# A change to a kernel

A Trainium2 kernel in Tile. Each change is traced through the code before it is run; then its result is given, and at the end why.

## The inputs

From the reference program:

~~~python
kernel_name = 'mk_prb_d1_jaxref_r4_a31bfd'
_drawn_inputs = setup_inputs
def setup_inputs(seed: int=0):
    np.random.seed(seed)
    _w = jnp.asarray
    def _L0_attn_setup():
        import jax, jax.numpy as jnp
        import numpy as np
        import math
        B, L, D_MODEL = (2, 512, 256)
        NUM_HEADS = 16
        FEATURE_DIM = 16
        HEAD_DIM = D_MODEL // NUM_HEADS
        EPS = 1e-12
        def taylor_exp(x):
            d = x.shape[-1]
            r2 = math.sqrt(2.0)
            rd = math.sqrt(d)
            rrd = math.sqrt(rd)
            x2 = (x[..., :, None] * x[..., None, :]).reshape(*x.shape[:-1], d * d) / r2
            ones = jnp.ones_like(x[..., :1])
            return jnp.concatenate([ones, x / rrd, x2 / rd], axis=-1)
        key = jax.random.key(seed)
        k0, k1, k2, k3, k4 = jax.random.split(key, 5)
        hidden_states = jax.random.normal(k0, (B, L, D_MODEL), dtype=jnp.float32)
        s = 1.0 / math.sqrt(D_MODEL)
        Wq = jax.random.normal(k1, (FEATURE_DIM * NUM_HEADS, D_MODEL), dtype=jnp.float32) * s
        Wk = jax.random.normal(k2, (FEATURE_DIM * NUM_HEADS, D_MODEL), dtype=jnp.float32) * s
        Wv = jax.random.normal(k3, (NUM_HEADS * HEAD_DIM, D_MODEL), dtype=jnp.float32) * s
        Wo = jax.random.normal(k4, (D_MODEL, NUM_HEADS * HEAD_DIM), dtype=jnp.float32) * s
        return {'hidden_states': hidden_states, 'Wq': Wq, 'Wk': Wk, 'Wv': Wv, 'Wo': Wo}
    _L0_attn_in = _L0_attn_setup()
    def _L0_ffn_setup():
        import jax, jax.numpy as jnp
        import numpy as np
        E = 8
        TOP_K = 2
        DIM = 256
        HID = 512
        key = jax.random.key(seed)
        k1, k2, k3, k4, k5 = jax.random.split(key, 5)
        s = 0.02
        x = jax.random.normal(k1, (2, 512, DIM), dtype=jnp.float32)
        Wg = jax.random.normal(k2, (DIM, E), dtype=jnp.float32) * s
        W1 = jax.random.normal(k3, (E, DIM, HID), dtype=jnp.float32) * s
        W2 = jax.random.normal(k4, (E, DIM, HID), dtype=jnp.float32) * s
        W3 = jax.random.normal(k5, (E, HID, DIM), dtype=jnp.float32) * s
        return {'x': x, 'Wg': Wg, 'W1': W1, 'W2': W2, 'W3': W3}
    _L0_ffn_in = _L0_ffn_setup()
    _d = {'L0_attn_hidden_states': _L0_attn_in['hidden_states'], 'L0_attn_Wq': _L0_attn_in['Wq'], 'L0_attn_Wk': _L0_attn_in['Wk'], 'L0_attn_Wv': _L0_attn_in['Wv'], 'L0_attn_Wo': _L0_attn_in['Wo'], 'L0_ffn_Wg': _L0_ffn_in['Wg'], 'L0_ffn_W1': _L0_ffn_in['W1'], 'L0_ffn_W2': _L0_ffn_in['W2'], 'L0_ffn_W3': _L0_ffn_in['W3']}
    _x0 = _d['L0_attn_hidden_states']
    _d['L0_attn_hidden_states'] = jax.random.normal(jax.random.fold_in(jax.random.key(seed), 1), (8, 512, 256), dtype=_x0.dtype)
    del _x0
    return _d
def setup_inputs(seed=0):
    import zlib
    import numpy as np
    out = dict(_drawn_inputs(seed))
    spreads = {}
    factors = {'L0_ffn_Wg': 3.884, 'L0_ffn_W1': 3.387, 'L0_ffn_W2': 3.356, 'L0_ffn_W3': 3.354}
    for name, (base, spread) in spreads.items():
        noise = np.random.default_rng([zlib.crc32(name.encode()), seed]).standard_normal(out[name].shape)
        drawn = base * np.exp(spread * noise) if base else spread * noise
        out[name] = jnp.asarray(drawn.astype(out[name].dtype))
    for name, factor in factors.items():
        out[name] = (out[name] * factor).astype(out[name].dtype)
    return out
~~~

## The kernel

This version passes the check below. Parts that the changes do not touch are left out, as marked.

~~~python
from contextlib import ExitStack
import concourse.bass as bass
import concourse.tile as tile
from concourse import mybir
from concourse.masks import make_identity
from concourse._compat import with_exitstack
F32 = mybir.dt.float32
FR = mybir.dt.float32r
BF = mybir.dt.bfloat16
I32 = mybir.dt.int32
AF = mybir.ActivationFunctionType
ALU = mybir.AluOpType
AX = mybir.AxisListType
PSUM = bass.MemoryType.PSUM
B, L, D = 8, 512, 256
NH, HD = 16, 16
NT = B * L
NTILE = NT // 128
E, HID = 8, 512
GRP = (384, 384, 352)
GMAX = max(GRP)
CAP = sum(GRP)
LEAD = 2
FRONT = 12
MIDS = 20
LATE = 1
HL = 5
POOLX = 1
VW = NH * (HD + 1) + 16
EPS_LN = 1e-5
EPS_DEN = 1e-12
@with_exitstack
def kernel_body(
# ... lines 34 to 43 left out
    w3: bass.AP,
    out: bass.AP,
    cap: int = CAP,
):
    nc = tc.nc
    ngrp = len(GRP)
    nslot = E * cap
    nrows = nslot + 128
    NPAD = (nslot - 2 * NT) // 128
    xf = x.rearrange("b l c -> (b l) c")
    of = out.rearrange("b l c -> (b l) c")
    qd = tc.dram_tile([B, 2, 2, HD, 8, L], F32, name="qd")
    kd = tc.dram_tile([B, 2, HD, 2, 8, L], F32, name="kd")
    xtd = tc.dram_tile([B, 128, 2, L], F32, name="xtd")
    yd = tc.dram_tile([B, 4, 128, L], F32, name="yd")
    zd = tc.dram_tile([B, NH, L], F32, name="zd")
    xa = tc.dram_tile([NT, D], F32, name="xa")
    xs = tc.dram_tile([nslot, D], F32, name="xs")
    ys = tc.dram_tile([nrows, D], F32, name="ys")
    wvd = tc.dram_tile([NTILE, 128, E], F32, name="wvd")
    const = ctx.enter_context(tc.tile_pool(name="const", bufs=1))
    work = ctx.enter_context(ExitStack())
    att = work.enter_context(tc.tile_pool(name="att", bufs=2))
    ps = work.enter_context(tc.tile_pool(name="ps", bufs=2, space=PSUM))
    def ps_sc():
        return ps.tile([128, 512], F32, tag="sc", name="sc", bufs=4)
    def ps_av():
        return ps.tile([128, 512], F32, tag="av", name="av", bufs=2)
    def ps_ms():
        return ps.tile([128, 512], F32, tag="ms", name="ms", bufs=2)
    ident = const.tile([128, 128], F32, name="ident")
    make_identity(nc, ident)
    mask = const.tile([128, 128], F32, name="mask")
    nc.gpsimd.memset(mask, 1.0)
    nc.gpsimd.affine_select(
        mask, mask, pattern=[[1, 128]], compare_op=ALU.is_ge, fill=0.0, base=0, channel_multiplier=-1
    )
    tri = const.tile([128, 128], BF, name="tri")
    ones = const.tile([128, 128], BF, name="ones")
    nc.gpsimd.memset(ones, 1.0)
    rowm = const.tile([128, 1], F32, name="rowm")
    nc.vector.tensor_reduce(rowm, ident[:, 16:128:32], AX.X, ALU.add)
    dcon = const.tile([128, B, 4], F32, name="dcon")
    for i in range(4):
        nc.gpsimd.memset(dcon[:, :, i : i + 1], 128.0 * i + 2.0 * EPS_DEN)
    nc.vector.tensor_scalar(dcon, dcon, rowm, None, ALU.mult)
    trash_i = const.tile([128, 1], I32, name="trash_i")
    nc.gpsimd.iota(trash_i, pattern=[[0, 1]], base=nslot, channel_multiplier=1)
    trash = const.tile([128, 1], F32, name="trash")
    nc.vector.tensor_copy(trash, trash_i)
    ew = const.tile([128, E], F32, name="ew")
    for e in range(E):
        nc.gpsimd.memset(ew[:, e : e + 1], float(E - e))
    zero = const.tile([128, D], F32, name="zero")
    nc.gpsimd.memset(zero, 0.0)
    pad_i = const.tile([128, NPAD], I32, name="pad_i")
    nc.gpsimd.iota(pad_i, pattern=[[128, NPAD]], base=0, channel_multiplier=1)
    padk = const.tile([128, NPAD], F32, name="padk")
    nc.vector.tensor_copy(padk, pad_i)
    def proj_w(name):
        return const.tile([128, 2, D], FR, name=name)
# ... lines 105 to 108 left out
    vts = [const.tile([128, 4, VW], F32, name=f"vt{i}") for i in range(2)]
    for vt in vts:
        nc.gpsimd.memset(vt, 1.0)
    carry = const.tile([128, 4, B, 4], F32, name="carry")
    wsel = const.tile([128, NTILE, 2], F32, name="wsel")
    loc = const.tile([128, NTILE, 2], I32, name="loc")
    locs = const.tile([128, NTILE, 2], I32, name="locs")
    plocs = const.tile([128, NPAD], I32, name="plocs")
    flag = const.tile([128, 1], I32, name="flag")
    def layernorm(pool, xt, n):
        st = pool.tile([128, n, 6], F32, tag="st", name="st")
        mv = pool.tile([128, n, 2], F32, tag="mv", name="mv")
        for t in range(n):
            nc.vector.bn_stats(st[:, t, :], xt[:, t, :])
        for t in range(n):
            nc.vector.bn_aggr(mv[:, t, :], st[:, t, :])
        ve = pool.tile([128, n], F32, tag="ve", name="ve")
        nc.vector.tensor_scalar(ve, mv[:, :, 1], EPS_LN, None, ALU.add)
        r0 = pool.tile([128, n], F32, tag="r0", name="r0")
        nc.scalar.activation(r0, ve, AF.Sqrt)
        nc.vector.reciprocal(r0, r0)
        t0 = pool.tile([128, n], F32, tag="t0", name="t0")
        nc.vector.tensor_tensor(t0, r0, r0, ALU.mult)
        nc.vector.tensor_tensor(t0, t0, ve, ALU.mult)
        nc.vector.tensor_scalar(t0, t0, -0.5, 1.5, ALU.mult, ALU.add)
        nc.vector.tensor_tensor(r0, r0, t0, ALU.mult)
        nc.vector.scalar_tensor_tensor(t0, mv[:, :, 0], -1.0, r0, ALU.mult, ALU.mult)
        for t in range(n):
            if t % 2 == 0:
                nc.scalar.activation(
                    xt[:, t, :],
                    xt[:, t, :],
                    AF.Identity,
                    bias=t0[:, t : t + 1],
                    scale=r0[:, t : t + 1],
                )
            else:
                nc.vector.tensor_scalar(
                    xt[:, t, :],
                    xt[:, t, :],
                    r0[:, t : t + 1],
                    t0[:, t : t + 1],
                    ALU.mult,
                    ALU.add,
                )
    def split(hi, lo, src):
        nc.scalar.copy(hi, src)
        nc.vector.tensor_tensor(lo, src, hi.bitcast(F32), ALU.subtract)
    def mm3(acc, pairs):
        n = len(pairs)
        for i, (l, r) in enumerate(pairs):
            nc.tensor.matmul(acc, lhsT=l, rhs=r, start=i == 0, stop=i == n - 1)
    p0 = ExitStack()
    p0p = p0.enter_context(tc.tile_pool(name="p0", bufs=2))
    p0x = p0.enter_context(tc.tile_pool(name="p0x", bufs=1))
    xn = p0x.tile([128, NTILE, D], F32, name="xn")
    trif = p0p.tile([128, 128], F32, name="trif", bufs=1)
    nc.vector.tensor_tensor(trif, mask, ident, ALU.subtract)
    nc.vector.tensor_copy(tri, trif)
    def load_x(b):
        nc.sync.dma_start(
            xn[:, 4 * b : 4 * b + 4, :], x[b].rearrange("(t p) c -> p t c", p=128)
        )
    def load_split(src, rows, cols, hi, lo, name):
        raw = p0p.tile([128, rows, cols], F32, tag="wraw", name=name, bufs=1)
        nc.sync.dma_start(raw, src.rearrange("(k p) o -> p k o", p=128))
        nc.gpsimd.tensor_copy(hi, raw)
        nc.gpsimd.tensor_tensor(lo, raw, hi.bitcast(F32), ALU.subtract)
        return raw
    wgf = p0p.tile([128, 2, 32], F32, name="wgf", bufs=1)
    nc.gpsimd.memset(wgf, 0.0)
    wvp = p0p.tile([128, 2, 4, 128], F32, name="wvp", bufs=1)
    load_x(0)
    load_x(1)
    nc.sync.dma_start(wgf[:, :, :E], wg.rearrange("(k p) o -> p k o", p=128))
    for b in range(2, B):
        load_x(b)
    nc.sync.dma_start(ys[nslot:nrows], zero)
    wv_raw = load_split(wvT, 2, D, wvh, wvl, "wv_raw")
    nc.gpsimd.memset(wvp, 0.0)
    for k in range(2):
        nc.gpsimd.tensor_copy(
            wvp[:, k].rearrange("p g (r s) -> p (g r) s", s=32)[:, :, :HD],
            wv_raw[:, k].rearrange("p (h d) -> p h d", d=HD),
# ... lines 193 to 196 left out
    lg = p0p.tile([128, NTILE, E], F32, name="lg", bufs=1)
    xT = p0p.tile([128, B, 2, L], F32, name="xT", bufs=1)
    xsum = p0p.tile([128, 2, B, 4], F32, name="xsum", bufs=1)
    nc.gpsimd.memset(xsum, 0.0)
    def p0_logits(b):
# ... lines 202 to 208 left out
        pl = ps_av()
# ... lines 210 to 218 left out
        lt = p0p.tile([128, 128], F32, tag="lt", name="lt")
        nc.vector.tensor_copy(lt, pl[:, :128])
        nc.tensor.transpose(pl[:, 128:256], lt, ident)
        nc.vector.tensor_copy(
            lg[:, 4 * b : 4 * b + 4, :],
            pl[:, 128:256].rearrange("p (t e) -> p t e", e=32)[:, :, :E],
        )
        nc.sync.dma_start(xtd[b], xT[:, b])
    def rt(name, shape, dt=F32):
        return p0p.tile(shape, dt, name=name, tag=name, bufs=1)
    S3 = [128, NTILE, E]
    M = [rt("M1", S3), rt("M2", S3)]
    v = [rt("v1", [128, NTILE]), rt("v2", [128, NTILE])]
    sel = rt("sel", [128, NTILE + 1, E], BF)
    nc.vector.memset(sel[:, NTILE, :], 0.0)
    esel = rt("esel", [128, NTILE, 2])
    def bc_e(t, n):
        return t.unsqueeze(2).to_broadcast([128, n, E])
    def bc_t(t, n):
        return t.unsqueeze(1).to_broadcast([128, n, E])
    def choose(t0, t1):
        n = t1 - t0
        ts = slice(t0, t1)
        tmp = rt("tmp", [128, n, E])
        tmx = rt("tmx", [128, n])
        lg2 = rt("lg2", [128, n, E])
        for s in range(2):
            cur = lg[:, ts, :] if s == 0 else lg2
            vs, ms = v[s][:, ts], M[s][:, ts, :]
            nc.vector.tensor_reduce(vs, cur, AX.X, ALU.max)
            nc.vector.tensor_tensor(tmp, cur, bc_e(vs, n), ALU.is_equal)
            nc.vector.tensor_tensor(tmp, tmp, bc_t(ew, n), ALU.mult)
            nc.vector.tensor_reduce(tmx, tmp, AX.X, ALU.max)
            nc.vector.tensor_tensor(ms, tmp, bc_e(tmx, n), ALU.is_equal)
            nc.vector.tensor_scalar(
                esel[:, ts, s], tmx, -float(cap), float(E * cap), ALU.mult, ALU.add
            )
            if s == 0:
                nc.vector.scalar_tensor_tensor(lg2, ms, -3.0e38, cur, ALU.mult, ALU.add)
        nc.vector.tensor_tensor(sel[:, ts, :], M[0][:, ts, :], M[1][:, ts, :], ALU.add)
    def route():
        n = (NTILE + 1) * E
        pr = ps_av()
        nc.tensor.matmul(
            pr[:, :n], lhsT=tri, rhs=sel.rearrange("p t e -> p (t e)"), start=True, stop=False
        )
        for t in range(NTILE):
# ... lines 266 to 275 left out
        cnt = rt("cnt", [128, E])
# ... lines 277 to 283 left out
        cur, nxt = ex2
# ... lines 285 to 308 left out
        over = rt("over", [128, NTILE, 2])
        slot = rt("slot", [128, NTILE, 2])
# ... lines 311 to 319 left out
        nc.vector.tensor_copy(locs, fs3)
        def scatter(ap, row):
            ins = nc.gpsimd.indirect_dma_start(
                out=xs,
                out_offset=bass.IndirectOffsetOnAxis(ap=ap, axis=0),
                in_=row,
                in_offset=None,
            ).ins
            tc.declare_no_dep(ins, group="dispatch", reason="slots are distinct")
            tc.add_to_no_dep_group("dispatch", ins)
        for t in range(NTILE):
            for s in range(2):
                scatter(locs[:, t, s : s + 1], xn[:, t, :])
        pl = rt("pl_", [128, NPAD])
        free_slot(pl, padk, NPAD, "plt")
        nc.vector.tensor_copy(plocs, pl)
        for q in range(NPAD):
            scatter(plocs[:, q : q + 1], zero)
        tr = rt("tr", [128, NTILE, 2])
        nc.vector.tensor_scalar(tr, slot, -1.0, trash, ALU.mult, ALU.add)
        nc.vector.tensor_tensor(tr, tr, over, ALU.mult)
        nc.vector.tensor_tensor(tr, tr, slot, ALU.add)
        nc.vector.tensor_copy(loc, tr)
        wt = rt("wt", [128, NTILE, 2])
        ex = rt("ex", [128, NTILE])
        nc.vector.tensor_tensor(ex, v[1], v[0], ALU.subtract)
        nc.scalar.activation(ex, ex, AF.Exp)
        nc.vector.tensor_scalar(wt[:, :, 0], ex, 1.0, None, ALU.add)
        nc.vector.reciprocal(wt[:, :, 0], wt[:, :, 0])
        nc.vector.tensor_tensor(wt[:, :, 1], ex, wt[:, :, 0], ALU.mult)
        nc.vector.tensor_tensor(over, over, wt, ALU.mult)
        nc.vector.tensor_tensor(wsel, wt, over, ALU.subtract)
        wov = rt("wov", S3)
        nc.vector.tensor_tensor(tmp, M[0], bc_e(over[:, :, 0], NTILE), ALU.mult)
        nc.vector.tensor_tensor(wov, M[1], bc_e(over[:, :, 1], NTILE), ALU.mult)
        nc.vector.tensor_tensor(wov, wov, tmp, ALU.add)
        nc.sync.dma_start(wvd.rearrange("t p e -> p t e"), wov)
        fl = rt("fl", [128, 1])
        nc.vector.tensor_reduce(fl, tot, AX.X, ALU.max)
        nc.vector.tensor_scalar(fl, fl, float(cap), float(NTILE), ALU.is_gt, ALU.mult)
        nc.vector.tensor_copy(flag, fl)
    front = [True]
    side = [False]
    def hl_tile(name):
        return att.tile([128, 2, L], FR, tag="hl", name=name, bufs=HL)
    def project_units(b):
        if front[0]:
            xt = xT[:, b]
        else:
            xt = att.tile([128, 2, L], F32, tag="xr", name="xt", bufs=2)
            nc.sync.dma_start(xt, xtd[b])
        yield
        xh, xl = hl_tile("xh"), hl_tile("xl")
        nc.scalar.copy(xh, xt)
        eng = nc.gpsimd if b < POOLX else nc.vector
        eng.tensor_tensor(xl, xt, xh.bitcast(F32), ALU.subtract)
        for t in range(4):
            pv = ps_ms()[:, :D]
            tk = slice(128 * t, 128 * t + 128)
            mm3(
                pv,
                [
                    (a[:, k, tk], w[:, k, :])
                    for k in range(2)
                    for a, w in ((xh, wvh), (xh, wvl), (xl, wvh))
                ],
            )
            nc.scalar.copy(
                vts[b % 2][:, t, : NH * (HD + 1)].rearrange("p (h s) -> p h s", s=HD + 1)[:, :, :HD],
                pv.rearrange("p (h d) -> p h d", d=HD),
            )
        yield
        for wh, wl, dst, isq in ((wqh, wql, qd, True), (wkh, wkl, kd, False)):
            for j in range(2):
                pq = ps_sc()
                cs = slice(128 * j, 128 * j + 128)
                mm3(
                    pq,
                    [
                        (w[:, k, cs], a[:, k, :])
                        for k in range(2)
                        for w, a in ((wh, xh), (wh, xl), (wl, xh))
                    ],
                )
                qs = hl_tile("qs")
                split(qs[:, 0, :], qs[:, 1, :], pq)
                if isq:
                    nc.sync.dma_start(
                        dst[b, j].rearrange("a d p n -> (d p) a n"), qs.bitcast(F32)
                    )
                else:
                    for a in range(2):
                        nc.sync.dma_start(dst[b, j, :, a], qs[:, a, :].bitcast(F32))
            yield
    def att_groups(b):
        vt = vts[b % 2]
        for g in range(4):
            qt = att.tile([128, 2 * L], FR, tag="qt", name="qt", bufs=2)
            kt = att.tile([128, 2 * L], FR, tag="kt", name="kt", bufs=2)
# ... lines 419 to 433 left out
            for blocks in ((0,), (1,), (2, 3)):
                w = 384 if blocks[0] else 512
                A = att.tile(
# ... lines 437 to 480 left out
            av = att.tile([128, 4, 128], F32, tag="avs", name="avs")
            nc.vector.tensor_tensor(
                av,
                pav.rearrange("p (i n) -> p i n", n=128),
                carry[:, g, b, :].unsqueeze(2).to_broadcast([128, 4, 128]),
                ALU.add,
            )
            nc.sync.dma_start(yd[b, g], av.rearrange("p i n -> p (i n)"))
            yield
    def att_finish(b, finish):
        den = att.tile([128, 64], F32, tag="den", name="den")
        yh4 = yd[b].rearrange("g (r s) n -> (g r) s n", s=32)
        nc.sync.dma_start(den, yh4[:, HD, :].rearrange("h (q n) -> h q n", n=64))
        nc.vector.reciprocal(den, den)
        nc.sync.dma_start(zd[b].rearrange("h (q n) -> (h q) n", n=64), den)
        yn = att.tile([128, 2, L], F32, tag="yn", name="yn", bufs=1)
        zn = att.tile([128, 2, L], F32, tag="zn", name="zn", bufs=1)
        for f in range(2):
            nc.sync.dma_start(yn[:, f], yh4[8 * f : 8 * f + 8, :HD, :])
            nc.sync.dma_start(
                zn[:, f], zd[b, 8 * f : 8 * f + 8, :].unsqueeze(1).to_broadcast([8, HD, L])
            )
        yield
        yh, yl = hl_tile("yh"), hl_tile("yl")
        for f in range(2):
            if side[0]:
                nc.gpsimd.tensor_tensor(yn[:, f], yn[:, f], zn[:, f], ALU.mult)
                nc.gpsimd.tensor_copy(yh[:, f], yn[:, f])
                nc.gpsimd.tensor_tensor(yl[:, f], yn[:, f], yh[:, f].bitcast(F32), ALU.subtract)
            else:
                nc.vector.tensor_tensor(yn[:, f], yn[:, f], zn[:, f], ALU.mult)
                split(yh[:, f], yl[:, f], yn[:, f])
        yield
        xr = att.tile([128, 4, D], F32, tag="xr", name="xr", bufs=2)
        nc.sync.dma_start(xr, x[b].rearrange("(t p) c -> p t c", p=128))
        for t in range(4):
            tk = slice(128 * t, 128 * t + 128)
            po = ps_ms()[:, :D]
            mm3(
                po,
                [
                    (a[:, f, tk], w[:, f, :])
                    for f in range(2)
                    for a, w in ((yh, woh), (yh, wol), (yl, woh))
                ],
            )
            nc.vector.tensor_tensor(xr[:, t, :], po, xr[:, t, :], ALU.add)
        finish(b, xr)
        yield
    def attend(finishes):
        for _ in project_units(0):
            yield
        before = iter(())
        for b in range(B):
            nxt = project_units(b + 1) if b + 1 < B else iter(())
            for _ in att_groups(b):
                next(before, None)
                next(nxt, None)
                yield
            before = att_finish(b, finishes[b])
        for _ in before:
            yield
    def store_attention(b, xr):
        nc.sync.dma_start(xa[L * b : L * b + L].rearrange("(t p) c -> p t c", p=128), xr)
    def p0_carry(b0, b1):
        for b in range(b0, b1):
            nc.vector.tensor_reduce(
                xsum[:, :, b, 1:4],
                xT[:, b, :, : 3 * 128].rearrange("p k (i n) -> p k i n", n=128),
                AX.X,
                ALU.add,
            )
        bs = slice(b0, b1)
        for i in range(2):
            nc.vector.tensor_tensor(
                xsum[:, :, bs, i + 2], xsum[:, :, bs, i + 2], xsum[:, :, bs, i + 1], ALU.add
            )
        pc = ps_ms()
        n = 4 * (b1 - b0)
        for g in range(4):
            for k in range(2):
                nc.tensor.matmul(
                    pc[:, n * g : n * g + n],
                    lhsT=wvp[:, k, g, :],
                    rhs=xsum[:, k, bs].rearrange("p b i -> p (b i)"),
                    start=k == 0,
                    stop=k == 1,
                )
        nc.vector.tensor_tensor(
            carry[:, :, bs, :].rearrange("p g b i -> p g (b i)"),
            pc[:, : 4 * n].rearrange("p (g s) -> p g s", g=4),
            dcon[:, bs].rearrange("p b i -> p (b i)").unsqueeze(1).to_broadcast([128, 4, n]),
            ALU.add,
        )
    finishes = {}
    stream = attend(finishes)
    steps = 0
    def advance(n):
        nonlocal steps
        while steps < n:
            next(stream)
            steps += 1
    for b in range(B):
        if b < 2 or b % 2 == 0:
            n = 4 if b < 2 else 8
            layernorm(p0p, xn[:, 4 * b : 4 * b + n, :], n)
        p0_logits(b)
        if b % 2:
            choose(4 * b - 4, 4 * b + 4)
        if b == LEAD:
            advance(4)
    route()
    p0_carry(0, B)
    for b in range(B - LATE):
        finishes[b] = store_attention
    advance(FRONT)
    front[0] = False
    p0.close()
    moes = ExitStack()
    moe = moes.enter_context(tc.tile_pool(name="moe", bufs=2))
    def weights(e):
        res = []
        for src, k, cols in ((w1[e], 2, HID), (w2[e], 2, HID), (w3[e], 4, D)):
            raw = moe.tile([128, 1024], F32, tag="raw", name="raw", bufs=2)
            nc.sync.dma_start(
                raw.rearrange("p (k o) -> p k o", k=k), src.rearrange("(k p) o -> p k o", p=128)
            )
            hi = moe.tile([128, 1024], FR, tag="whi", name="whi", bufs=5)
            lo = moe.tile([128, 1024], FR, tag="wlo", name="wlo", bufs=5)
            nc.vector.tensor_copy(hi, raw)
            nc.gpsimd.tensor_tensor(lo, raw, hi.bitcast(F32), ALU.subtract)
            res.append(
                (hi.rearrange("p (k o) -> p k o", k=k), lo.rearrange("p (k o) -> p k o", k=k))
            )
        return res
    def runs(gi):
        full, rest = GRP[gi] // 128, GRP[gi] % 128
        return [(0, full, 128)] + ([(full, full + 1, rest)] if rest else [])
    def fetch(e, gi):
        base = e * cap + sum(GRP[:gi])
        xr = moe.tile([128, 3, D], F32, tag="xsr", name="xsr")
        for t0, t1, p in runs(gi):
            nc.sync.dma_start(
                xr[:p, t0:t1, :],
                xs[base + 128 * t0 : base + 128 * t0 + p * (t1 - t0)].rearrange(
                    "(t p) c -> p t c", p=p
                ),
            )
        return xr
    def transposed(gi, xr):
        n = GRP[gi]
        xh = moe.tile([128, 2, GMAX], FR, tag="xsh", name="xsh")
        xl = moe.tile([128, 2, GMAX], FR, tag="xsl", name="xsl")
        for k in range(2):
            pt = ps_ms()
            for t in range(3):
                p = min(128, n - 128 * t)
                nc.tensor.transpose(
                    pt[:, 128 * t : 128 * t + p],
                    xr[:p, t, 128 * k : 128 * k + 128],
                    ident[:p, :p],
                )
            split(xh[:, k, :n], xl[:, k, :n], pt[:, :n])
        return xh, xl
    def gated(gi, ws, xhl):
        n = GRP[gi]
        (w1h, w1l), (w2h, w2l), _ = ws
        xh, xl = xhl
        ph = moe.tile([128, 4, GMAX], FR, tag="ph", name="ph")
        pl = moe.tile([128, 4, GMAX], FR, tag="pl", name="pl")
        for m in range(4):
            cs = slice(128 * m, 128 * m + 128)
            acc = []
            for wh, wl in ((w1h, w1l), (w2h, w2l)):
                pp = ps_sc()[:, :n]
                mm3(
                    pp,
                    [
                        (w[:, k, cs], a[:, k, :n])
                        for k in range(2)
                        for w, a in ((wh, xh), (wh, xl), (wl, xh))
                    ],
                )
                acc.append(pp)
            sh = moe.tile([128, GMAX], F32, tag="sh", name="sh")[:, :n]
            nc.scalar.activation(sh, acc[0], AF.Silu)
            nc.vector.tensor_tensor(sh, acc[1], sh, ALU.mult)
            nc.scalar.copy(ph[:, m, :n], sh)
            nc.gpsimd.tensor_tensor(pl[:, m, :n], sh, ph[:, m, :n].bitcast(F32), ALU.subtract)
        return ph, pl
    def project(e, gi, ws, phl):
        w3h, w3l = ws[2]
        ph, pl = phl
        base = e * cap + sum(GRP[:gi])
        yo = moe.tile([128, 3, D], F32, tag="yo", name="yo", bufs=1)
        for t in range(3):
            p = min(128, GRP[gi] - 128 * t)
            tk = slice(128 * t, 128 * t + p)
            py = ps_ms()[:p, :D]
            mm3(
                py,
                [
                    (a[:, m, tk], w[:, m, :])
                    for m in range(4)
                    for a, w in ((ph, w3h), (ph, w3l), (pl, w3h))
                ],
            )
            nc.scalar.copy(yo[:p, t, :], py)
        for t0, t1, p in runs(gi):
            nc.sync.dma_start(
                ys[base + 128 * t0 : base + 128 * t0 + p * (t1 - t0)].rearrange(
                    "(t p) c -> p t c", p=p
                ),
                yo[:p, t0:t1, :],
            )
    def experts():
        units = [(e, gi) for e in range(E) for gi in range(ngrp)]
        n = len(units)
        W = {0: weights(0)}
        X = {0: fetch(*units[0]), 1: fetch(*units[1])}
        T = {0: transposed(0, X.pop(0))}
        prev = None
        for i, (e, gi) in enumerate(units):
            if i + 2 < n:
                X[i + 2] = fetch(*units[i + 2])
            cur = (e, gi, W[e], gated(gi, W[e], T.pop(i)))
            if gi == 0 and e + 1 < E:
                W[e + 1] = weights(e + 1)
            if i + 1 < n:
                T[i + 1] = transposed(units[i + 1][1], X.pop(i + 1))
            if prev is not None:
                project(*prev)
            prev = cur
            yield
        project(*prev)
        yield
    def run(*gens):
        for g in gens:
            for _ in g:
                pass
    nunit = E * ngrp
    side[0] = True
    for i, _ in enumerate(experts()):
        advance(FRONT + min(MIDS, (i + 1) * MIDS // nunit))
    moes.close()
    side[0] = False
    cmb = work.enter_context(tc.tile_pool(name="cmb", bufs=2))
    yg = {}
    def gather(b):
        for t in range(4 * b, 4 * b + 4):
            for s in range(2):
                g = cmb.tile([128, D], F32, tag="yg", name="yg", bufs=48)
                nc.gpsimd.indirect_dma_start(
                    out=g,
                    out_offset=None,
                    in_=ys,
                    in_offset=bass.IndirectOffsetOnAxis(ap=loc[:, t, s : s + 1], axis=0),
                )
                yg[t, s] = g
    def add_experts(b, xr):
        for t in range(4):
            for s in range(2):
                nc.vector.scalar_tensor_tensor(
                    xr[:, t, :],
                    yg.pop((4 * b + t, s)),
                    wsel[:, 4 * b + t, s : s + 1],
                    xr[:, t, :],
                    ALU.mult,
                    ALU.add,
                )
            yield
        nc.sync.dma_start(of[L * b : L * b + L].rearrange("(t p) c -> p t c", p=128), xr)
    def combine(b, xr):
        run(add_experts(b, xr))
    def combine_stored(batches):
        for b in batches:
            xr = cmb.tile([128, 4, D], F32, tag="cx", name="cx", bufs=3)
            nc.sync.dma_start(xr, xa[L * b : L * b + L].rearrange("(t p) c -> p t c", p=128))
            yield from add_experts(b, xr)
    for b in range(B):
        gather(b)
    for b in range(B - LATE, B):
        finishes[b] = combine
    rest = combine_stored(range(B - LATE))
    left = 4 * B + 7 - steps
    for i in range(left):
        for _ in range(-(-4 * (B - LATE) // left)):
            next(rest, None)
        advance(steps + 1)
    run(rest)
    work.close()
    op = ctx.enter_context(tc.tile_pool(name="op", bufs=2))
    ops = ctx.enter_context(tc.tile_pool(name="ops", bufs=2, space=PSUM))
    nt = nc.values_load(flag[0:1, 0:1], min_val=0, max_val=NTILE)
    with tc.For_i(0, nt, 1) as it:
        rows = bass.ds(it * 128, 128)
        xt = op.tile([128, 1, D], F32, name="oxt")
        nc.sync.dma_start(xt[:, 0, :], xf[rows, :])
        wo_ = op.tile([128, E], F32, name="owv")
        nc.sync.dma_start(wo_, wvd[bass.ds(it, 1), :, :].rearrange("t p e -> p (t e)"))
        acc = op.tile([128, D], F32, name="oacc")
        nc.sync.dma_start(acc, of[rows, :])
        layernorm(op, xt, 1)
        xT = op.tile([128, 2, 128], F32, name="oxT")
        pt = ops.tile([128, 2, 128], F32, tag="opt", name="opt")
# ... lines 786 to 788 left out
        for e in range(E):
            wt = []
            for src, k, cols in ((w1[e], 2, HID), (w2[e], 2, HID), (w3[e], 4, D)):
                w = op.tile([128, k, cols], F32, tag=f"ow{len(wt)}", name="ow")
                nc.sync.dma_start(w, src.rearrange("(k p) o -> p k o", p=128))
                wt.append(w)
            po = op.tile([128, 4, 128], F32, tag="opo", name="opo")
            for m in range(4):
                pp = []
                for w in wt[:2]:
                    q = ops.tile([128, 128], F32, tag="oph", name="oph", bufs=4)
# ... lines 800 to 810 left out
            py = ops.tile([128, D], F32, tag="opy", name="opy")
            for m in range(4):
                nc.tensor.matmul(
                    py, lhsT=po[:, m, :], rhs=wt[2][:, m, :], start=m == 0, stop=m == 3
                )
            nc.vector.scalar_tensor_tensor(
                acc, py, wo_[:, e : e + 1], acc, ALU.mult, ALU.add
            )
        nc.sync.dma_start(of[rows, :], acc)
def kernel(**inputs):
    import numpy as np
    import concourse.bacc as bacc
    from concourse.bass_utils import run_bass_kernel_spmd
    a = {k: np.asarray(v) for k, v in inputs.items()}
    def heads(w):
        return w.T.reshape(D, 8, 2, HD).transpose(0, 2, 3, 1).reshape(D, D)
# ... lines 827 to 839 left out
    for name, arr in data.items():
        arr = np.ascontiguousarray(arr)
        arrays[f"in_{name}"] = arr
        args.append(
            nc.dram_tensor(f"in_{name}", arr.shape, mybir.dt.from_np(arr.dtype), kind="ExternalInput").ap()
        )
    o = nc.dram_tensor("out_0", (B, L, D), F32, kind="ExternalOutput").ap()
    with tile.TileContext(nc, schedule_with_timeline_sim=True) as tc:
        kernel_body(tc, *args, o)
    r = run_bass_kernel_spmd(nc, [arrays], core_ids=[0])
    return r.results[0]["out_0"]
~~~

## The check

Each version is built for the chip and then run in the instruction-level simulator with its race detector on. The run must end, and the outputs must be finite and agree with the reference within bounds. A version can fail by a data race, a semaphore race, a deadlock, NaN or inf, wrong values, a read of memory that it has not written, or a refusal by the build. The simulator fills memory that was never written with NaN and refuses most reads of bytes that still belong to an earlier tile. Tile gives a tile its slot at its first write; tiles of one tag take their slots in the order in which the code first writes them, while other ready work may be reordered; a deadlock over slots is found when the kernel is built.

## Change 1, to the kernel above

~~~diff
--- before.py
+++ after.py
@@ -21,11 +21,14 @@
 GMAX = max(GRP)
 CAP = sum(GRP)
 LEAD = 2
-FRONT = 12
-MIDS = 20
-LATE = 1
+FRONT = 13
+TAILU = 2
+XTS = 2
+QS = 'ss'
 HL = 5
+YB = 1
 POOLX = 1
+XW = D + 1 + E
 VW = NH * (HD + 1) + 16
 EPS_LN = 1e-5
 EPS_DEN = 1e-12
@@ -47,20 +50,17 @@
 ):
     nc = tc.nc
     ngrp = len(GRP)
+    WQ, XQ = (nc.scalar if c == 'a' else nc.sync for c in QS)
     nslot = E * cap
-    nrows = nslot + 128
     NPAD = (nslot - 2 * NT) // 128
     xf = x.rearrange("b l c -> (b l) c")
-    of = out.rearrange("b l c -> (b l) c")
     qd = tc.dram_tile([B, 2, 2, HD, 8, L], F32, name="qd")
     kd = tc.dram_tile([B, 2, HD, 2, 8, L], F32, name="kd")
     xtd = tc.dram_tile([B, 128, 2, L], F32, name="xtd")
     yd = tc.dram_tile([B, 4, 128, L], F32, name="yd")
     zd = tc.dram_tile([B, NH, L], F32, name="zd")
-    xa = tc.dram_tile([NT, D], F32, name="xa")
-    xs = tc.dram_tile([nslot, D], F32, name="xs")
-    ys = tc.dram_tile([nrows, D], F32, name="ys")
-    wvd = tc.dram_tile([NTILE, 128, E], F32, name="wvd")
+    xs = tc.dram_tile([nslot, XW], F32, name="xs")
+    wvd = tc.dram_tile([128, NTILE, E], F32, name="wvd")
     const = ctx.enter_context(tc.tile_pool(name="const", bufs=1))
     work = ctx.enter_context(ExitStack())
     att = work.enter_context(tc.tile_pool(name="att", bufs=2))
@@ -88,13 +88,13 @@
         nc.gpsimd.memset(dcon[:, :, i : i + 1], 128.0 * i + 2.0 * EPS_DEN)
     nc.vector.tensor_scalar(dcon, dcon, rowm, None, ALU.mult)
     trash_i = const.tile([128, 1], I32, name="trash_i")
-    nc.gpsimd.iota(trash_i, pattern=[[0, 1]], base=nslot, channel_multiplier=1)
+    nc.gpsimd.iota(trash_i, pattern=[[0, 1]], base=NT, channel_multiplier=1)
     trash = const.tile([128, 1], F32, name="trash")
     nc.vector.tensor_copy(trash, trash_i)
     ew = const.tile([128, E], F32, name="ew")
     for e in range(E):
         nc.gpsimd.memset(ew[:, e : e + 1], float(E - e))
-    zero = const.tile([128, D], F32, name="zero")
+    zero = const.tile([128, XW], F32, name="zero")
     nc.gpsimd.memset(zero, 0.0)
     pad_i = const.tile([128, NPAD], I32, name="pad_i")
     nc.gpsimd.iota(pad_i, pattern=[[128, NPAD]], base=0, channel_multiplier=1)
@@ -110,10 +110,11 @@
     for vt in vts:
         nc.gpsimd.memset(vt, 1.0)
     carry = const.tile([128, 4, B, 4], F32, name="carry")
-    wsel = const.tile([128, NTILE, 2], F32, name="wsel")
-    loc = const.tile([128, NTILE, 2], I32, name="loc")
-    locs = const.tile([128, NTILE, 2], I32, name="locs")
-    plocs = const.tile([128, NPAD], I32, name="plocs")
+    pos_i = const.tile([128, 3 * ngrp], I32, name="pos_i")
+    nc.gpsimd.iota(pos_i, pattern=[[128, 3 * ngrp]], base=0, channel_multiplier=1)
+    posl = const.tile([128, 3 * ngrp], F32, name="posl")
+    nc.vector.tensor_copy(posl, pos_i)
+    pads = const.tile([128, E, 3 * ngrp], F32, name="pads")
     flag = const.tile([128, 1], I32, name="flag")
     def layernorm(pool, xt, n):
         st = pool.tile([128, n, 6], F32, tag="st", name="st")
@@ -161,13 +162,18 @@
     p0 = ExitStack()
     p0p = p0.enter_context(tc.tile_pool(name="p0", bufs=2))
     p0x = p0.enter_context(tc.tile_pool(name="p0x", bufs=1))
-    xn = p0x.tile([128, NTILE, D], F32, name="xn")
+    xn = p0x.tile([128, NTILE, XW], F32, name="xn")
+    locs = p0x.tile([128, NTILE, 2], I32, name="locs")
+    plocs = p0x.tile([128, NPAD], I32, name="plocs")
+    tok_i = p0p.tile([128, NTILE], I32, name="tok_i", bufs=1)
+    nc.gpsimd.iota(tok_i, pattern=[[128, NTILE]], base=0, channel_multiplier=1)
+    nc.vector.tensor_copy(xn[:, :, D], tok_i)
     trif = p0p.tile([128, 128], F32, name="trif", bufs=1)
     nc.vector.tensor_tensor(trif, mask, ident, ALU.subtract)
     nc.vector.tensor_copy(tri, trif)
     def load_x(b):
         nc.sync.dma_start(
-            xn[:, 4 * b : 4 * b + 4, :], x[b].rearrange("(t p) c -> p t c", p=128)
+            xn[:, 4 * b : 4 * b + 4, :D], x[b].rearrange("(t p) c -> p t c", p=128)
         )
     def load_split(src, rows, cols, hi, lo, name):
         raw = p0p.tile([128, rows, cols], F32, tag="wraw", name=name, bufs=1)
@@ -183,7 +189,9 @@
     nc.sync.dma_start(wgf[:, :, :E], wg.rearrange("(k p) o -> p k o", p=128))
     for b in range(2, B):
         load_x(b)
-    nc.sync.dma_start(ys[nslot:nrows], zero)
+    nc.sync.dma_start(out[NT:], zero[:, :D])
+    for b in range(B):
+        nc.sync.dma_start(out[L * b : L * b + L], x[b])
     wv_raw = load_split(wvT, 2, D, wvh, wvl, "wv_raw")
     nc.gpsimd.memset(wvp, 0.0)
     for k in range(2):
@@ -223,7 +231,8 @@
             lg[:, 4 * b : 4 * b + 4, :],
             pl[:, 128:256].rearrange("p (t e) -> p t e", e=32)[:, :, :E],
         )
-        nc.sync.dma_start(xtd[b], xT[:, b])
+        if b >= XTS:
+            nc.sync.dma_start(xtd[b], xT[:, b])
     def rt(name, shape, dt=F32):
         return p0p.tile(shape, dt, name=name, tag=name, bufs=1)
     S3 = [128, NTILE, E]
@@ -257,6 +266,18 @@
                 nc.vector.scalar_tensor_tensor(lg2, ms, -3.0e38, cur, ALU.mult, ALU.add)
         nc.vector.tensor_tensor(sel[:, ts, :], M[0][:, ts, :], M[1][:, ts, :], ALU.add)
     def route():
+        wt = rt("wt", [128, NTILE, 2])
+        ex = rt("ex", [128, NTILE])
+        nc.vector.tensor_tensor(ex, v[1], v[0], ALU.subtract)
+        nc.scalar.activation(ex, ex, AF.Exp)
+        nc.vector.tensor_scalar(wt[:, :, 0], ex, 1.0, None, ALU.add)
+        nc.vector.reciprocal(wt[:, :, 0], wt[:, :, 0])
+        nc.vector.tensor_tensor(wt[:, :, 1], ex, wt[:, :, 0], ALU.mult)
+        wrow = xn[:, :, D + 1 :]
+        wtmp = rt("tmpr", S3)
+        nc.vector.tensor_tensor(wrow, M[0], bc_e(wt[:, :, 0], NTILE), ALU.mult)
+        nc.vector.tensor_tensor(wtmp, M[1], bc_e(wt[:, :, 1], NTILE), ALU.mult)
+        nc.vector.tensor_tensor(wrow, wrow, wtmp, ALU.add)
         n = (NTILE + 1) * E
         pr = ps_av()
         nc.tensor.matmul(
@@ -335,35 +356,25 @@
         nc.vector.tensor_copy(plocs, pl)
         for q in range(NPAD):
             scatter(plocs[:, q : q + 1], zero)
-        tr = rt("tr", [128, NTILE, 2])
-        nc.vector.tensor_scalar(tr, slot, -1.0, trash, ALU.mult, ALU.add)
-        nc.vector.tensor_tensor(tr, tr, over, ALU.mult)
-        nc.vector.tensor_tensor(tr, tr, slot, ALU.add)
-        nc.vector.tensor_copy(loc, tr)
-        wt = rt("wt", [128, NTILE, 2])
-        ex = rt("ex", [128, NTILE])
-        nc.vector.tensor_tensor(ex, v[1], v[0], ALU.subtract)
-        nc.scalar.activation(ex, ex, AF.Exp)
-        nc.vector.tensor_scalar(wt[:, :, 0], ex, 1.0, None, ALU.add)
-        nc.vector.reciprocal(wt[:, :, 0], wt[:, :, 0])
-        nc.vector.tensor_tensor(wt[:, :, 1], ex, wt[:, :, 0], ALU.mult)
+        for e in range(E):
+            nc.vector.tensor_scalar(
+                pads[:, e], posl, cnt[:, e : e + 1], trash, ALU.is_ge, ALU.mult
+            )
         nc.vector.tensor_tensor(over, over, wt, ALU.mult)
-        nc.vector.tensor_tensor(wsel, wt, over, ALU.subtract)
         wov = rt("wov", S3)
         nc.vector.tensor_tensor(tmp, M[0], bc_e(over[:, :, 0], NTILE), ALU.mult)
         nc.vector.tensor_tensor(wov, M[1], bc_e(over[:, :, 1], NTILE), ALU.mult)
         nc.vector.tensor_tensor(wov, wov, tmp, ALU.add)
-        nc.sync.dma_start(wvd.rearrange("t p e -> p t e"), wov)
+        nc.sync.dma_start(wvd, wov)
         fl = rt("fl", [128, 1])
         nc.vector.tensor_reduce(fl, tot, AX.X, ALU.max)
         nc.vector.tensor_scalar(fl, fl, float(cap), float(NTILE), ALU.is_gt, ALU.mult)
         nc.vector.tensor_copy(flag, fl)
-    front = [True]
     side = [False]
     def hl_tile(name):
         return att.tile([128, 2, L], FR, tag="hl", name=name, bufs=HL)
     def project_units(b):
-        if front[0]:
+        if b < XTS:
             xt = xT[:, b]
         else:
             xt = att.tile([128, 2, L], F32, tag="xr", name="xt", bufs=2)
@@ -487,7 +498,7 @@
             )
             nc.sync.dma_start(yd[b, g], av.rearrange("p i n -> p (i n)"))
             yield
-    def att_finish(b, finish):
+    def att_finish(b):
         den = att.tile([128, 64], F32, tag="den", name="den")
         yh4 = yd[b].rearrange("g (r s) n -> (g r) s n", s=32)
         nc.sync.dma_start(den, yh4[:, HD, :].rearrange("h (q n) -> h q n", n=64))
@@ -512,7 +523,6 @@
                 split(yh[:, f], yl[:, f], yn[:, f])
         yield
         xr = att.tile([128, 4, D], F32, tag="xr", name="xr", bufs=2)
-        nc.sync.dma_start(xr, x[b].rearrange("(t p) c -> p t c", p=128))
         for t in range(4):
             tk = slice(128 * t, 128 * t + 128)
             po = ps_ms()[:, :D]
@@ -524,24 +534,29 @@
                     for a, w in ((yh, woh), (yh, wol), (yl, woh))
                 ],
             )
-            nc.vector.tensor_tensor(xr[:, t, :], po, xr[:, t, :], ALU.add)
-        finish(b, xr)
+            nc.vector.tensor_copy(xr[:, t, :], po)
+        nc.gpsimd.dma_start(
+            out[L * b : L * b + L].rearrange("(t p) c -> p t c", p=128), xr, accum_op=ALU.add
+        )
         yield
-    def attend(finishes):
-        for _ in project_units(0):
+    def attend():
+        nxt = project_units(0)
+        for _ in nxt:
             yield
         before = iter(())
+        nxt = project_units(1)
+        next(nxt)
         for b in range(B):
-            nxt = project_units(b + 1) if b + 1 < B else iter(())
-            for _ in att_groups(b):
+            for g, _ in enumerate(att_groups(b)):
                 next(before, None)
                 next(nxt, None)
+                if g == 3 and b + 2 < B:
+                    nxt = project_units(b + 2)
+                    next(nxt)
                 yield
-            before = att_finish(b, finishes[b])
+            before = att_finish(b)
         for _ in before:
             yield
-    def store_attention(b, xr):
-        nc.sync.dma_start(xa[L * b : L * b + L].rearrange("(t p) c -> p t c", p=128), xr)
     def p0_carry(b0, b1):
         for b in range(b0, b1):
             nc.vector.tensor_reduce(
@@ -572,8 +587,7 @@
             dcon[:, bs].rearrange("p b i -> p (b i)").unsqueeze(1).to_broadcast([128, 4, n]),
             ALU.add,
         )
-    finishes = {}
-    stream = attend(finishes)
+    stream = attend()
     steps = 0
     def advance(n):
         nonlocal steps
@@ -583,7 +597,7 @@
     for b in range(B):
         if b < 2 or b % 2 == 0:
             n = 4 if b < 2 else 8
-            layernorm(p0p, xn[:, 4 * b : 4 * b + n, :], n)
+            layernorm(p0p, xn[:, 4 * b : 4 * b + n, :D], n)
         p0_logits(b)
         if b % 2:
             choose(4 * b - 4, 4 * b + 4)
@@ -591,10 +605,7 @@
             advance(4)
     route()
     p0_carry(0, B)
-    for b in range(B - LATE):
-        finishes[b] = store_attention
     advance(FRONT)
-    front[0] = False
     p0.close()
     moes = ExitStack()
     moe = moes.enter_context(tc.tile_pool(name="moe", bufs=2))
@@ -602,13 +613,14 @@
         res = []
         for src, k, cols in ((w1[e], 2, HID), (w2[e], 2, HID), (w3[e], 4, D)):
             raw = moe.tile([128, 1024], F32, tag="raw", name="raw", bufs=2)
-            nc.sync.dma_start(
+            WQ.dma_start(
                 raw.rearrange("p (k o) -> p k o", k=k), src.rearrange("(k p) o -> p k o", p=128)
             )
             hi = moe.tile([128, 1024], FR, tag="whi", name="whi", bufs=5)
             lo = moe.tile([128, 1024], FR, tag="wlo", name="wlo", bufs=5)
             nc.vector.tensor_copy(hi, raw)
-            nc.gpsimd.tensor_tensor(lo, raw, hi.bitcast(F32), ALU.subtract)
+            eng = nc.gpsimd if e else nc.vector
+            eng.tensor_tensor(lo, raw, hi.bitcast(F32), ALU.subtract)
             res.append(
                 (hi.rearrange("p (k o) -> p k o", k=k), lo.rearrange("p (k o) -> p k o", k=k))
             )
@@ -618,15 +630,21 @@
         return [(0, full, 128)] + ([(full, full + 1, rest)] if rest else [])
     def fetch(e, gi):
         base = e * cap + sum(GRP[:gi])
-        xr = moe.tile([128, 3, D], F32, tag="xsr", name="xsr")
+        xr = moe.tile([128, 3, XW], F32, tag="xsr", name="xsr")
+        to = moe.tile([128, 3], I32, tag="to", name="to", bufs=4)
+        wl = moe.tile([128, 3], F32, tag="wl", name="wl", bufs=4)
         for t0, t1, p in runs(gi):
-            nc.sync.dma_start(
+            XQ.dma_start(
                 xr[:p, t0:t1, :],
                 xs[base + 128 * t0 : base + 128 * t0 + p * (t1 - t0)].rearrange(
                     "(t p) c -> p t c", p=p
                 ),
             )
-        return xr
+            nc.vector.tensor_tensor(
+                to[:p, t0:t1], xr[:p, t0:t1, D], pads[:p, e, 3 * gi + t0 : 3 * gi + t1], ALU.max
+            )
+            nc.vector.tensor_copy(wl[:p, t0:t1], xr[:p, t0:t1, D + 1 + e])
+        return xr, to, wl
     def transposed(gi, xr):
         n = GRP[gi]
         xh = moe.tile([128, 2, GMAX], FR, tag="xsh", name="xsh")
@@ -666,13 +684,13 @@
             nc.scalar.activation(sh, acc[0], AF.Silu)
             nc.vector.tensor_tensor(sh, acc[1], sh, ALU.mult)
             nc.scalar.copy(ph[:, m, :n], sh)
-            nc.gpsimd.tensor_tensor(pl[:, m, :n], sh, ph[:, m, :n].bitcast(F32), ALU.subtract)
+            eng = nc.gpsimd if side[0] else nc.vector
+            eng.tensor_tensor(pl[:, m, :n], sh, ph[:, m, :n].bitcast(F32), ALU.subtract)
         return ph, pl
-    def project(e, gi, ws, phl):
+    def project(gi, ws, phl, to, wl):
         w3h, w3l = ws[2]
         ph, pl = phl
-        base = e * cap + sum(GRP[:gi])
-        yo = moe.tile([128, 3, D], F32, tag="yo", name="yo", bufs=1)
+        yo = moe.tile([128, 3, D], F32, tag="yo", name="yo", bufs=YB)
         for t in range(3):
             p = min(128, GRP[gi] - 128 * t)
             tk = slice(128 * t, 128 * t + p)
@@ -685,89 +703,45 @@
                     for a, w in ((ph, w3h), (ph, w3l), (pl, w3h))
                 ],
             )
-            nc.scalar.copy(yo[:p, t, :], py)
-        for t0, t1, p in runs(gi):
-            nc.sync.dma_start(
-                ys[base + 128 * t0 : base + 128 * t0 + p * (t1 - t0)].rearrange(
-                    "(t p) c -> p t c", p=p
-                ),
-                yo[:p, t0:t1, :],
-            )
+            nc.scalar.activation(yo[:p, t, :], py, AF.Copy, scale=wl[:p, t : t + 1])
+            ins = nc.gpsimd.indirect_dma_start(
+                out=out,
+                out_offset=bass.IndirectOffsetOnAxis(ap=to[:p, t : t + 1], axis=0),
+                in_=yo[:p, t, :],
+                in_offset=None,
+                compute_op=ALU.add,
+            ).ins
+            group = f"put{len(puts)}"
+            tc.declare_no_dep(ins, group=group, reason="an expert's tokens are distinct")
+            tc.add_to_no_dep_group(group, ins)
+        puts.append(gi)
+    puts = []
     def experts():
         units = [(e, gi) for e in range(E) for gi in range(ngrp)]
         n = len(units)
         W = {0: weights(0)}
         X = {0: fetch(*units[0]), 1: fetch(*units[1])}
-        T = {0: transposed(0, X.pop(0))}
+        T = {0: transposed(0, X[0][0])}
         prev = None
         for i, (e, gi) in enumerate(units):
             if i + 2 < n:
                 X[i + 2] = fetch(*units[i + 2])
-            cur = (e, gi, W[e], gated(gi, W[e], T.pop(i)))
+            cur = (gi, W[e], gated(gi, W[e], T.pop(i)), *X.pop(i)[1:])
             if gi == 0 and e + 1 < E:
                 W[e + 1] = weights(e + 1)
             if i + 1 < n:
-                T[i + 1] = transposed(units[i + 1][1], X.pop(i + 1))
+                T[i + 1] = transposed(units[i + 1][1], X[i + 1][0])
             if prev is not None:
                 project(*prev)
             prev = cur
             yield
         project(*prev)
-        yield
-    def run(*gens):
-        for g in gens:
-            for _ in g:
-                pass
-    nunit = E * ngrp
+    total = 4 * B + 7
+    nunit = E * ngrp - TAILU
     side[0] = True
     for i, _ in enumerate(experts()):
-        advance(FRONT + min(MIDS, (i + 1) * MIDS // nunit))
+        advance(min(total, FRONT + (i + 1) * (total - FRONT) // nunit))
     moes.close()
-    side[0] = False
-    cmb = work.enter_context(tc.tile_pool(name="cmb", bufs=2))
-    yg = {}
-    def gather(b):
-        for t in range(4 * b, 4 * b + 4):
-            for s in range(2):
-                g = cmb.tile([128, D], F32, tag="yg", name="yg", bufs=48)
-                nc.gpsimd.indirect_dma_start(
-                    out=g,
-                    out_offset=None,
-                    in_=ys,
-                    in_offset=bass.IndirectOffsetOnAxis(ap=loc[:, t, s : s + 1], axis=0),
-                )
-                yg[t, s] = g
-    def add_experts(b, xr):
-        for t in range(4):
-            for s in range(2):
-                nc.vector.scalar_tensor_tensor(
-                    xr[:, t, :],
-                    yg.pop((4 * b + t, s)),
-                    wsel[:, 4 * b + t, s : s + 1],
-                    xr[:, t, :],
-                    ALU.mult,
-                    ALU.add,
-                )
-            yield
-        nc.sync.dma_start(of[L * b : L * b + L].rearrange("(t p) c -> p t c", p=128), xr)
-    def combine(b, xr):
-        run(add_experts(b, xr))
-    def combine_stored(batches):
-        for b in batches:
-            xr = cmb.tile([128, 4, D], F32, tag="cx", name="cx", bufs=3)
-            nc.sync.dma_start(xr, xa[L * b : L * b + L].rearrange("(t p) c -> p t c", p=128))
-            yield from add_experts(b, xr)
-    for b in range(B):
-        gather(b)
-    for b in range(B - LATE, B):
-        finishes[b] = combine
-    rest = combine_stored(range(B - LATE))
-    left = 4 * B + 7 - steps
-    for i in range(left):
-        for _ in range(-(-4 * (B - LATE) // left)):
-            next(rest, None)
-        advance(steps + 1)
-    run(rest)
     work.close()
     op = ctx.enter_context(tc.tile_pool(name="op", bufs=2))
     ops = ctx.enter_context(tc.tile_pool(name="ops", bufs=2, space=PSUM))
@@ -777,9 +751,9 @@
         xt = op.tile([128, 1, D], F32, name="oxt")
         nc.sync.dma_start(xt[:, 0, :], xf[rows, :])
         wo_ = op.tile([128, E], F32, name="owv")
-        nc.sync.dma_start(wo_, wvd[bass.ds(it, 1), :, :].rearrange("t p e -> p (t e)"))
+        nc.sync.dma_start(wo_, wvd[:, bass.ds(it, 1), :].rearrange("p t e -> p (t e)"))
         acc = op.tile([128, D], F32, name="oacc")
-        nc.sync.dma_start(acc, of[rows, :])
+        nc.sync.dma_start(acc, out[rows, :])
         layernorm(op, xt, 1)
         xT = op.tile([128, 2, 128], F32, name="oxT")
         pt = ops.tile([128, 2, 128], F32, tag="opt", name="opt")
@@ -816,7 +790,7 @@
             nc.vector.scalar_tensor_tensor(
                 acc, py, wo_[:, e : e + 1], acc, ALU.mult, ALU.add
             )
-        nc.sync.dma_start(of[rows, :], acc)
+        nc.sync.dma_start(out[rows, :], acc)
 def kernel(**inputs):
     import numpy as np
     import concourse.bacc as bacc
@@ -843,8 +817,8 @@
         args.append(
             nc.dram_tensor(f"in_{name}", arr.shape, mybir.dt.from_np(arr.dtype), kind="ExternalInput").ap()
         )
-    o = nc.dram_tensor("out_0", (B, L, D), F32, kind="ExternalOutput").ap()
+    o = nc.dram_tensor("out_0", (NT + 128, D), F32, kind="ExternalOutput").ap()
     with tile.TileContext(nc, schedule_with_timeline_sim=True) as tc:
         kernel_body(tc, *args, o)
     r = run_bass_kernel_spmd(nc, [arrays], core_ids=[0])
-    return r.results[0]["out_0"]
+    return r.results[0]["out_0"][:NT].reshape(B, L, D)
~~~

### Trace

1. Hunks in order.
- Constants: `FRONT=13`, `XTS=2`, `XW=265`, `YB=1`, `TAILU=2`.
- `WQ`, `XQ` are both `nc.sync`. `xa`, `ys`, `of` are removed; `xs` rows widen to 265; `wvd` becomes [128,32,8].
- `trash` base becomes `NT`; `zero` widens.
- New `posl`, `pads` [128,8,9]; `locs`, `plocs` move to `p0x`; `xn` widens, column 256 holds the token number.
- `out` is seeded by DMAs; `xtd` is written only for b >= 2.
- `route` writes gate weights into `xn[:, :, 257:]` and builds `pads`; tag `tmpr`.
- `project_units` picks `xT` for b < 2; `att_finish` accumulates into `out`; `attend` prefetches `xt` (tag `xr`, bufs 2).
- `fetch` makes `to`, `wl` (bufs 4); `project` scatter-adds into `out`, groups `put{n}`.
- The combine phase is removed; the tail loop uses `out`; `out` is [4224,256].

2. Step counts. `attend` yields 4 + 8·4 + 3 = 39 = `total`. With `nunit` = 22: i=0 gives 13+26//22 = 14, i=10 gives 26, i=21 gives 39, and `min` holds it at 39. The stream is never asked for a 40th step. `side[0]` stays true; nothing after the loop reads it.

3. Projection schedule. `project_units` has four segments: load, V, Q, K. After `next(nxt)` does the load, g=0 runs V, g=1 Q, g=2 K, g=3 exhausts it and starts b+2's load. For b=6, 8 < 8 fails, and batch 7's units were started at b=5, g=3. V of batch b+1 goes to `vts[(b+1)%2]` during batch b, which reads the other tile. `xT[:, 1]` is read at step 5, before `p0.close()` at step 13. `xtd[2]` is first read at step 8, after all `p0_logits`.

4. Does tag `xr` (2 slots) form a cycle? First writes in code order: xt(2) at b=0 g=3; then in b=1: xt(2) read at g=0, xr(finish 0) at g=2, xt(3) at g=3; b=2: xt(3) read at g=0, xr(finish 1), xt(4). xt(3) takes xt(2)'s slot, free since g=0. xr(finish 1) takes xr(finish 0)'s slot, freed by its accumulate DMA, traced a batch earlier. Each release precedes its taker.

5. Tag `hl` (5 slots): xh, xl, qs, qs, yh, yl, qs, qs per batch. `yl`, the sixth, takes the slot of the previous occupant five back or any free one. Q's `qs` tiles are released by their DMAs to `qd` before g=2, so at most xh, xl, yh, yl and one qs are live: five. yh and yl are consumed by finish's third segment at g=2, traced before K's `qs`.

6. Tags `xsr`, `to`, `wl`. fetch(i+2) needs the `xsr` slot of X[i], whose readers are `transposed` (trip i−1) and the two vector ops inside fetch(i). At trip i, `to` of units i−1, i, i+1, i+2 are live: four, equal to `bufs=4`. to(i+2) takes to(i−2)'s slot, last read by project(i−2) in trip i−1.

7. Unwritten bytes? Group 2 has 352 rows: runs (0,2,128) and (2,3,96). `to[:96, 2:3]` and `wl[:96, 2:3]` are written; `project` reads `[:p]` with p=96 for t=2. `xn` columns 256 and 257–264 are written before the dispatch scatters, and padding rows come from the 265-wide `zero`. `NPAD` = (8960−8192)/128 = 6. All 4224 rows of `out` are seeded before any add. `wtmp` under tag `tmpr` is dead after the third op, so sharing that tag with a `tmp` would not cycle.

8. Destination indices. `posl[p,j]` = 128j+p. Groups start at 0, 384, 768, which are j = 0, 3, 6; j=8 with 96 rows reaches 1119 = cap−1. `pads` = (position >= cnt)·(4096+p). A used slot gives max(token, 0) = token; a free slot gives 4096+p, at most 4223, inside `out`. The values are exact in fp32. A free slot may hold an overflowing token's row; `pads` sends it to trash, and the tail loop adds it through `wvd`. The lines giving `cnt` and `free_slot` are left out.

9. Within one scatter, are the indices unique? One expert holds a token once, and trash rows differ by partition. The Trainium skill, DMA: Bandwidth & Descriptors, demands uniqueness inside one indirect DMA; it is met.

10. Across the three scatters of one `project`. `len(puts)` is constant until `puts.append(gi)`, so t=0,1,2 share a group and lose their mutual ordering. Real tokens are distinct across them. Do trash rows repeat? Slot t, partition p, maps to 4096+p for every t. A repeat needs the same p free in two blocks of one unit.
- The selections total 8192 over 8 experts, so the smallest count is at most 1024.
- Group 2 covers positions 768–895, 896–1023, 1024–1119.
- With cnt <= 1023, block t=1 has position 1023 free (p=127) and more below it; block t=2 is wholly free for p = 0..95.
- The two blocks share a row when 896+p >= cnt for some p <= 95, that is cnt <= 991.
- Pure sampling gives a spread of about sqrt(4096·0.25·0.75) = 28 around 1024. `Wg` columns of unequal norm (256 random entries, about 4% spread) widen it. The smallest of eight counts very likely falls under 991.

11. Following it. For such an expert, scatter t=1 and scatter t=2 both read-modify-write `out[4096+p]` for p from cnt−896 to 95. `declare_no_dep` has removed the only edge between them. Their sources are different slices `yo[:p, t, :]`, so no tile dependency links them. Both issue from GpSimd, but the Trainium skill, DMA: Bandwidth & Descriptors, states that DMAs on one queue are not ordered, and that an accumulate beside another access of the same bytes needs a wait on the earlier completion. No such wait is traced. The rows are discarded by `[:NT]`, so values are unharmed, yet the accesses are two unordered writes to the same DRAM bytes.

12. Between groups and against the attention accumulate: `put{n}` names differ per unit, and the `att_finish` DMA and the seeding DMAs are in no group, so their write-after-write edges on `out` stay. A token's two experts are in different units, hence ordered. All accumulates issue from GpSimd, the engine that supports them.

13. Operands. `activation(..., AF.Copy, scale=wl[:p, t:t+1])` takes an fp32 per-partition pointer from partition 0. `tensor_tensor` max writes int32 from two fp32 SBUF inputs at the same start partition. `eng = nc.vector` for e=0 reads SBUF only. The Trainium skill does not say whether an fp32-to-int32 max is refused.

14. Space. `xn` grows 32·9·4 = 1152 bytes, `xsr` 216, `pads` 288; `loc`, `wsel` and the `cmb` pool go. The total cannot be formed from the printed lines.

15. Weighing. Slot cycles close in steps 4–6, unwritten reads in step 7, values in step 8. A build refusal would come first but has no printed cause. The remaining fault is the pair of no-dependency scatter-adds in the last group of an under-filled expert, meeting in trash rows 4096+p. It depends on one count being at most 991, which is likely. The forecast is a data race on `out`.

Verdict before the run: it fails with a data race (chance of passing: 27 in 100).

### Result

The version failed with a data race.

~~~text
RaceCondition: Single-core race (core 0)
READ(out_0) without proper synchronization with prior op WRITE(out_0) that updates DMASW3_49 to 208, but this READ only waited on DMASW3_49 >= 192. Both are SDMA packets (numbered per (queue, engine) ring, over the whole run, in the order their producers registered them): prior is packet #99 on SWDGE queue 0 (qPoolDynamic) engine 13; current is packet #100 on SWDGE queue 0 (qPoolDynamic) engine 14: different SDMA engines of one queue, and nothing but a waited semaphore orders packets across engines. Remedy: wait the earlier DMA's semaphore before issuing the later one, or keep every packet of  [cut]
Prior Instruction I-4651 :  PL DMACopy wait:S[Activation_49]>=455 out=[dt.float32@out_0_set:[[256, 4224], [1, 256]]] in=[dt.float32@yo_4617_set+256:[[768, 128], [1, 256]], dt.int32@to_3672_set+1:[[3, 128], [1, 1]], R[Pool_last_index_4649]] queue=qPoolDynamic mode=Copy oob_is_err=True cce_op=AluOpType.add single_packet=False ant_dge_precooked=False  update:S[DMASW3_49]+=16
Current Instruction I-4668 :  PL DMACopy wait:S[Activation_49]>=456 out=[dt.float32@out_0_set:[[256, 4224], [1, 256]]] in=[dt.float32@yo_4617_set+512:[[768, 96], [1, 256]], dt.int32@to_3672_set+2:[[3, 96], [1, 1]], R[Pool_last_index_4666]] queue=qPoolDynamic mode=Copy oob_is_err=True cce_op=AluOpType.add single_packet=False ant_dge_precooked=False  update:S[DMASW4_49]+=16
~~~

## Trying a fix

Steps 10 and 11 found this fault. I-4651 and I-4668 are the scatters t=1 (`to` offset 1, 128 rows) and t=2 (offset 2, 96 rows) of one `project`; the second waited for DMASW3_49 at 192, not 208. Each block needs its own trash rows.

~~~diff
--- before.py
+++ after.py
@@ -115,4 +115,7 @@
     posl = const.tile([128, 3 * ngrp], F32, name="posl")
     nc.vector.tensor_copy(posl, pos_i)
+    trows = const.tile([128, 3 * ngrp], F32, name="trows")
+    for j in range(3 * ngrp):
+        nc.vector.tensor_scalar(trows[:, j : j + 1], trash, 128.0 * (j % 3), None, ALU.add)
     pads = const.tile([128, E, 3 * ngrp], F32, name="pads")
     flag = const.tile([128, 1], I32, name="flag")
@@ -190,5 +193,6 @@
     for b in range(2, B):
         load_x(b)
-    nc.sync.dma_start(out[NT:], zero[:, :D])
+    for t in range(3):
+        nc.sync.dma_start(out[NT + 128 * t : NT + 128 * t + 128], zero[:, :D])
     for b in range(B):
         nc.sync.dma_start(out[L * b : L * b + L], x[b])
@@ -358,6 +362,6 @@
             scatter(plocs[:, q : q + 1], zero)
         for e in range(E):
-            nc.vector.tensor_scalar(
-                pads[:, e], posl, cnt[:, e : e + 1], trash, ALU.is_ge, ALU.mult
+            nc.vector.scalar_tensor_tensor(
+                pads[:, e], posl, cnt[:, e : e + 1], trows, ALU.is_ge, ALU.mult
             )
         nc.vector.tensor_tensor(over, over, wt, ALU.mult)
@@ -818,5 +822,5 @@
             nc.dram_tensor(f"in_{name}", arr.shape, mybir.dt.from_np(arr.dtype), kind="ExternalInput").ap()
         )
-    o = nc.dram_tensor("out_0", (NT + 128, D), F32, kind="ExternalOutput").ap()
+    o = nc.dram_tensor("out_0", (NT + 3 * 128, D), F32, kind="ExternalOutput").ap()
     with tile.TileContext(nc, schedule_with_timeline_sim=True) as tc:
         kernel_body(tc, *args, o)
~~~

Free slots of block t now go to 4096+128t+p, so the three scatters of a group share no row; the largest index, 4479, lies inside the 4480 rows, all seeded. Units stay ordered, as their groups differ. `trows` adds 36 bytes of data per partition. The remaining risk is a later fault that the race hid, in the later experts, the attention accumulates or the tail. Chance of passing: 83 in 100.

The patched version was refused by the build.

~~~text
ValueError: Not enough space for pool "moe" with 96.5 kb per partition, max_allocated=0 in MemoryType.SB. There was 96.46875 kb per partition left
  Pool allocated at kernel.py:615
  line 826, in kernel: kernel_body(tc, *args, o)
~~~

### A second try, on top of the first

The first try's cause has not been tested: its patch fell short on space, so nothing ran. Pool `moe` needs 96.5 kb, which is 98816 bytes per partition, and 96.46875 kb, 98784 bytes, are left: 32 bytes short. The only tile the patch added is `trows` in `const`, a pool that stays open under `moe`: nine fp32 values, 36 bytes, likely 64 with padding to 32. Three columns are enough, since its values repeat every three. `posl` also holds nine values in 36 bytes; with three more it holds 48, still inside 64. So the trash rows go into spare columns of `posl`, at no further space, and each group of three blocks of `pads` multiplies by them.

~~~diff
--- before.py
+++ after.py
@@ -113,9 +113,9 @@
     pos_i = const.tile([128, 3 * ngrp], I32, name="pos_i")
     nc.gpsimd.iota(pos_i, pattern=[[128, 3 * ngrp]], base=0, channel_multiplier=1)
-    posl = const.tile([128, 3 * ngrp], F32, name="posl")
-    nc.vector.tensor_copy(posl, pos_i)
-    trows = const.tile([128, 3 * ngrp], F32, name="trows")
-    for j in range(3 * ngrp):
-        nc.vector.tensor_scalar(trows[:, j : j + 1], trash, 128.0 * (j % 3), None, ALU.add)
+    posl = const.tile([128, 3 * ngrp + 3], F32, name="posl")
+    nc.vector.tensor_copy(posl[:, : 3 * ngrp], pos_i)
+    for t in range(3):
+        c = 3 * ngrp + t
+        nc.vector.tensor_scalar(posl[:, c : c + 1], trash, 128.0 * t, None, ALU.add)
     pads = const.tile([128, E, 3 * ngrp], F32, name="pads")
     flag = const.tile([128, 1], I32, name="flag")
@@ -362,7 +362,13 @@
             scatter(plocs[:, q : q + 1], zero)
         for e in range(E):
-            nc.vector.scalar_tensor_tensor(
-                pads[:, e], posl, cnt[:, e : e + 1], trows, ALU.is_ge, ALU.mult
-            )
+            for g in range(ngrp):
+                nc.vector.scalar_tensor_tensor(
+                    pads[:, e, 3 * g : 3 * g + 3],
+                    posl[:, 3 * g : 3 * g + 3],
+                    cnt[:, e : e + 1],
+                    posl[:, 3 * ngrp :],
+                    ALU.is_ge,
+                    ALU.mult,
+                )
         nc.vector.tensor_tensor(over, over, wt, ALU.mult)
         wov = rt("wov", S3)
~~~

With padding to 32 bytes the constants take what they took in the version that was built before, so `moe` fits again. Block t of every group still sends free slots to 4096+128t+p, inside the 4480 seeded rows, and the three scatters share no row. The columns of `posl` are read where written. What remains is a fault that the race hid in later units, the accumulates or the tail. Chance of passing: 85 in 100.

The patched version passed the check.

The run confirms that free slots of block t can go to rows 4096+128t+p without a race, and that spare columns of `posl` fit where `trows` did not; it was not made on a chip. The patch cures the fault for the check and keeps the no-dependency groups, so it adds no order between the scatters. It costs 256 more rows of `out`, two more seeding DMAs and more vector instructions for `pads`.

## Why change 1 failed

The deciding rule is that being on one queue does not order accumulating DMAs to the same bytes; the message states that nothing but a waited semaphore orders packets on different engines of one queue, and the Trainium skill, DMA: Bandwidth & Descriptors, asks for that wait between accumulates to the same bytes on one ring too. A `declare_no_dep` group is therefore sound only while no two of its DMAs that nothing else orders name the same row. Before the change, each slot was stored to its own `ys` row, and the trash rows were only read after one zero fill. On a chip, lost additions would fall only in rows that `[:NT]` discards.

On a chip. Only the checker objects to this; by the code and the pages no harm to the result on a chip follows (not run).

The trace in hindsight. Steps 10 and 11 decided it: they named the t=1 and t=2 scatters of group 2 and the bound 991.

Step 5 is false in "xh, xl, qs, qs, yh, yl, qs, qs" and "`yl`, the sixth". `next(before, None)` runs before `next(nxt, None)`, so the order is xh, xl, yh, yl, then four `qs`, and `yl` is fourth. The count of five live tiles still holds.

Step 10's "and more below it" is false at `cnt` = 1023, where position 1023 is the only free one in block t=1; the bound 991 does not rest on it.

Step 8, and both patches with it, rested on the left-out `cnt` and `free_slot` lines. Step 10 estimated the smallest count, and the race makes a count of at most 991 likely. The build accepted the int32 max of step 13. Step 14 left the space open: the failing version fitted, but the first try's one small tile left `moe` 32 bytes short. The patched version showed no second fault of the change.

To carry over. When indirect scatter-adds are put in one `declare_no_dep` group, compute the destination rows of padding or trash slots as well as real tokens, and check that no two DMAs of the group can name the same row unless some other wait orders them.
